# One-hot builds for the looked-up fields moved from the vector engine to the gpsimd queue, merged with the gathers in one precomputed order

A Trainium2 kernel in raw Bass, reviewed for correctness before it was run.

## The reference

~~~python
import numpy as np
import jax
import jax.numpy as jnp
def _softmax(x, axis=-1):
    return jax.nn.softmax(x, axis=axis)
def _gelu(x):
    return jax.nn.gelu(x, approximate=True)
def _silu(x):
    return jax.nn.silu(x)
def _sigmoid(x):
    return jax.nn.sigmoid(x)
def _layernorm(x, axis=-1, eps=1e-05):
    m = jnp.mean(x, axis=axis, keepdims=True)
    v = jnp.var(x, axis=axis, keepdims=True)
    return (x - m) / jnp.sqrt(v + eps)
def _scatter_add(tgt, idx, src, axis=0):
    return tgt.at[idx].add(src)
def _segment_sum(src, seg, n):
    return jax.ops.segment_sum(src, seg, n)
kernel_name = 'mk_dlrm_tower_d1_rec_r8_db6373'
def setup_inputs(seed: int=0):
    np.random.seed(seed)
    _w = jnp.asarray
    def _rec_inputs():
        import jax
        import jax.numpy as jnp
        _tk = jax.random.key(seed)
        dense_ctx = jax.random.normal(jax.random.fold_in(_tk, 190), (2048, 16), jnp.float32)
        ids = jnp.stack([jax.random.randint(jax.random.fold_in(_tk, 200 + f), (2048,), 0, v, jnp.int32) for f, v in enumerate([1000, 12500, 1250, 1250, 12500, 125000, 125000, 125000, 12500, 1250, 1000, 12500, 12500, 12500, 125000, 125000, 1250, 125000, 12500, 12500, 12500, 12500, 1250, 1250, 1000, 12500, 12500, 1250, 1250, 12500, 1000, 12500, 12500, 12500, 1000, 12500, 1250, 1250, 1000, 1000])], axis=1)
        tbl_0 = 0.05 * jax.random.normal(jax.random.fold_in(_tk, 500 + 0), (1000, 32), jnp.float32)
        tbl_1 = 0.05 * jax.random.normal(jax.random.fold_in(_tk, 500 + 1), (12500, 32), jnp.float32)
        tbl_2 = 0.05 * jax.random.normal(jax.random.fold_in(_tk, 500 + 2), (1250, 32), jnp.float32)
        tbl_3 = 0.05 * jax.random.normal(jax.random.fold_in(_tk, 500 + 3), (1250, 32), jnp.float32)
        tbl_4 = 0.05 * jax.random.normal(jax.random.fold_in(_tk, 500 + 4), (12500, 32), jnp.float32)
        tbl_5 = 0.05 * jax.random.normal(jax.random.fold_in(_tk, 500 + 5), (125000, 32), jnp.float32)
        tbl_6 = 0.05 * jax.random.normal(jax.random.fold_in(_tk, 500 + 6), (125000, 32), jnp.float32)
        tbl_7 = 0.05 * jax.random.normal(jax.random.fold_in(_tk, 500 + 7), (125000, 32), jnp.float32)
        tbl_8 = 0.05 * jax.random.normal(jax.random.fold_in(_tk, 500 + 8), (12500, 32), jnp.float32)
        tbl_9 = 0.05 * jax.random.normal(jax.random.fold_in(_tk, 500 + 9), (1250, 32), jnp.float32)
        tbl_10 = 0.05 * jax.random.normal(jax.random.fold_in(_tk, 500 + 10), (1000, 32), jnp.float32)
        tbl_11 = 0.05 * jax.random.normal(jax.random.fold_in(_tk, 500 + 11), (12500, 32), jnp.float32)
        tbl_12 = 0.05 * jax.random.normal(jax.random.fold_in(_tk, 500 + 12), (12500, 32), jnp.float32)
        tbl_13 = 0.05 * jax.random.normal(jax.random.fold_in(_tk, 500 + 13), (12500, 32), jnp.float32)
        tbl_14 = 0.05 * jax.random.normal(jax.random.fold_in(_tk, 500 + 14), (125000, 32), jnp.float32)
        tbl_15 = 0.05 * jax.random.normal(jax.random.fold_in(_tk, 500 + 15), (125000, 32), jnp.float32)
        tbl_16 = 0.05 * jax.random.normal(jax.random.fold_in(_tk, 500 + 16), (1250, 32), jnp.float32)
        tbl_17 = 0.05 * jax.random.normal(jax.random.fold_in(_tk, 500 + 17), (125000, 32), jnp.float32)
        tbl_18 = 0.05 * jax.random.normal(jax.random.fold_in(_tk, 500 + 18), (12500, 32), jnp.float32)
        tbl_19 = 0.05 * jax.random.normal(jax.random.fold_in(_tk, 500 + 19), (12500, 32), jnp.float32)
        tbl_20 = 0.05 * jax.random.normal(jax.random.fold_in(_tk, 500 + 20), (12500, 32), jnp.float32)
        tbl_21 = 0.05 * jax.random.normal(jax.random.fold_in(_tk, 500 + 21), (12500, 32), jnp.float32)
        tbl_22 = 0.05 * jax.random.normal(jax.random.fold_in(_tk, 500 + 22), (1250, 32), jnp.float32)
        tbl_23 = 0.05 * jax.random.normal(jax.random.fold_in(_tk, 500 + 23), (1250, 32), jnp.float32)
        tbl_24 = 0.05 * jax.random.normal(jax.random.fold_in(_tk, 500 + 24), (1000, 32), jnp.float32)
        tbl_25 = 0.05 * jax.random.normal(jax.random.fold_in(_tk, 500 + 25), (12500, 32), jnp.float32)
        tbl_26 = 0.05 * jax.random.normal(jax.random.fold_in(_tk, 500 + 26), (12500, 32), jnp.float32)
        tbl_27 = 0.05 * jax.random.normal(jax.random.fold_in(_tk, 500 + 27), (1250, 32), jnp.float32)
        tbl_28 = 0.05 * jax.random.normal(jax.random.fold_in(_tk, 500 + 28), (1250, 32), jnp.float32)
        tbl_29 = 0.05 * jax.random.normal(jax.random.fold_in(_tk, 500 + 29), (12500, 32), jnp.float32)
        tbl_30 = 0.05 * jax.random.normal(jax.random.fold_in(_tk, 500 + 30), (1000, 32), jnp.float32)
        tbl_31 = 0.05 * jax.random.normal(jax.random.fold_in(_tk, 500 + 31), (12500, 32), jnp.float32)
        tbl_32 = 0.05 * jax.random.normal(jax.random.fold_in(_tk, 500 + 32), (12500, 32), jnp.float32)
        tbl_33 = 0.05 * jax.random.normal(jax.random.fold_in(_tk, 500 + 33), (12500, 32), jnp.float32)
        tbl_34 = 0.05 * jax.random.normal(jax.random.fold_in(_tk, 500 + 34), (1000, 32), jnp.float32)
        tbl_35 = 0.05 * jax.random.normal(jax.random.fold_in(_tk, 500 + 35), (12500, 32), jnp.float32)
        tbl_36 = 0.05 * jax.random.normal(jax.random.fold_in(_tk, 500 + 36), (1250, 32), jnp.float32)
        tbl_37 = 0.05 * jax.random.normal(jax.random.fold_in(_tk, 500 + 37), (1250, 32), jnp.float32)
        tbl_38 = 0.05 * jax.random.normal(jax.random.fold_in(_tk, 500 + 38), (1000, 32), jnp.float32)
        tbl_39 = 0.05 * jax.random.normal(jax.random.fold_in(_tk, 500 + 39), (1000, 32), jnp.float32)
        _rk = jax.random.fold_in(_tk, 7)
        W_top1 = 0.0354441 * jax.random.normal(jax.random.fold_in(_tk, 801), (796, 512), jnp.float32)
        W_top2 = 0.0441942 * jax.random.normal(jax.random.fold_in(_tk, 802), (512, 256), jnp.float32)
        W_top3 = 0.0625 * jax.random.normal(jax.random.fold_in(_tk, 803), (256, 1), jnp.float32)
        b_top1 = jnp.zeros((512,), jnp.float32)
        b_top2 = jnp.zeros((256,), jnp.float32)
        return (dense_ctx, ids, tbl_0, tbl_1, tbl_2, tbl_3, tbl_4, tbl_5, tbl_6, tbl_7, tbl_8, tbl_9, tbl_10, tbl_11, tbl_12, tbl_13, tbl_14, tbl_15, tbl_16, tbl_17, tbl_18, tbl_19, tbl_20, tbl_21, tbl_22, tbl_23, tbl_24, tbl_25, tbl_26, tbl_27, tbl_28, tbl_29, tbl_30, tbl_31, tbl_32, tbl_33, tbl_34, tbl_35, tbl_36, tbl_37, tbl_38, tbl_39, W_top1, b_top1, W_top2, b_top2, W_top3)
    dense_ctx, ids, tbl_0, tbl_1, tbl_2, tbl_3, tbl_4, tbl_5, tbl_6, tbl_7, tbl_8, tbl_9, tbl_10, tbl_11, tbl_12, tbl_13, tbl_14, tbl_15, tbl_16, tbl_17, tbl_18, tbl_19, tbl_20, tbl_21, tbl_22, tbl_23, tbl_24, tbl_25, tbl_26, tbl_27, tbl_28, tbl_29, tbl_30, tbl_31, tbl_32, tbl_33, tbl_34, tbl_35, tbl_36, tbl_37, tbl_38, tbl_39, W_top1, b_top1, W_top2, b_top2, W_top3 = _rec_inputs()
    def _L0_rec_setup():
        import jax, jax.numpy as jnp
        import numpy as np
        NUM_FIELDS = 40
        EMBED_DIM = 32
        BATCH = 512
        NUM_PAIRS = NUM_FIELDS * (NUM_FIELDS - 1) // 2
        key = jax.random.key(seed)
        k1, k2 = jax.random.split(key)
        inputs = jax.random.normal(k1, (BATCH, NUM_FIELDS, EMBED_DIM), dtype=jnp.float32)
        std = (2.0 / (EMBED_DIM + EMBED_DIM)) ** 0.5
        bilinear_matrices = jax.random.normal(k2, (NUM_PAIRS, EMBED_DIM, EMBED_DIM), dtype=jnp.float32) * std
        return {'inputs': inputs, 'bilinear_matrices': bilinear_matrices}
    _L0_rec_all = _L0_rec_setup()
    _L0_rec_in = {k: v for k, v in _L0_rec_all.items() if k in ('bilinear_matrices',)}
    del _L0_rec_all
    return {'dense_ctx': dense_ctx, 'ids': ids, 'tbl_0': tbl_0, 'tbl_1': tbl_1, 'tbl_2': tbl_2, 'tbl_3': tbl_3, 'tbl_4': tbl_4, 'tbl_5': tbl_5, 'tbl_6': tbl_6, 'tbl_7': tbl_7, 'tbl_8': tbl_8, 'tbl_9': tbl_9, 'tbl_10': tbl_10, 'tbl_11': tbl_11, 'tbl_12': tbl_12, 'tbl_13': tbl_13, 'tbl_14': tbl_14, 'tbl_15': tbl_15, 'tbl_16': tbl_16, 'tbl_17': tbl_17, 'tbl_18': tbl_18, 'tbl_19': tbl_19, 'tbl_20': tbl_20, 'tbl_21': tbl_21, 'tbl_22': tbl_22, 'tbl_23': tbl_23, 'tbl_24': tbl_24, 'tbl_25': tbl_25, 'tbl_26': tbl_26, 'tbl_27': tbl_27, 'tbl_28': tbl_28, 'tbl_29': tbl_29, 'tbl_30': tbl_30, 'tbl_31': tbl_31, 'tbl_32': tbl_32, 'tbl_33': tbl_33, 'tbl_34': tbl_34, 'tbl_35': tbl_35, 'tbl_36': tbl_36, 'tbl_37': tbl_37, 'tbl_38': tbl_38, 'tbl_39': tbl_39, 'W_top1': W_top1, 'b_top1': b_top1, 'W_top2': W_top2, 'b_top2': b_top2, 'W_top3': W_top3, 'L0_rec_bilinear_matrices': _L0_rec_in['bilinear_matrices']}
def reference(dense_ctx, ids, tbl_0, tbl_1, tbl_2, tbl_3, tbl_4, tbl_5, tbl_6, tbl_7, tbl_8, tbl_9, tbl_10, tbl_11, tbl_12, tbl_13, tbl_14, tbl_15, tbl_16, tbl_17, tbl_18, tbl_19, tbl_20, tbl_21, tbl_22, tbl_23, tbl_24, tbl_25, tbl_26, tbl_27, tbl_28, tbl_29, tbl_30, tbl_31, tbl_32, tbl_33, tbl_34, tbl_35, tbl_36, tbl_37, tbl_38, tbl_39, W_top1, b_top1, W_top2, b_top2, W_top3, L0_rec_bilinear_matrices):
    import jax
    import jax.numpy as jnp
    def _L0_rec_ref(inputs, bilinear_matrices):
        import jax, jax.numpy as jnp
        import numpy as np
        NUM_FIELDS = 40
        EMBED_DIM = 32
        BATCH = 512
        NUM_PAIRS = NUM_FIELDS * (NUM_FIELDS - 1) // 2
        num_fields = inputs.shape[1]
        iidx, jidx = jnp.triu_indices(num_fields, k=1)
        xi = inputs[:, iidx, :]
        xj = inputs[:, jidx, :]
        out = jnp.einsum('bpd,pde,bpe->bp', xi, bilinear_matrices, xj)
        return out
    e = jnp.stack([tbl_0[ids[:, 0]], tbl_1[ids[:, 1]], tbl_2[ids[:, 2]], tbl_3[ids[:, 3]], tbl_4[ids[:, 4]], tbl_5[ids[:, 5]], tbl_6[ids[:, 6]], tbl_7[ids[:, 7]], tbl_8[ids[:, 8]], tbl_9[ids[:, 9]], tbl_10[ids[:, 10]], tbl_11[ids[:, 11]], tbl_12[ids[:, 12]], tbl_13[ids[:, 13]], tbl_14[ids[:, 14]], tbl_15[ids[:, 15]], tbl_16[ids[:, 16]], tbl_17[ids[:, 17]], tbl_18[ids[:, 18]], tbl_19[ids[:, 19]], tbl_20[ids[:, 20]], tbl_21[ids[:, 21]], tbl_22[ids[:, 22]], tbl_23[ids[:, 23]], tbl_24[ids[:, 24]], tbl_25[ids[:, 25]], tbl_26[ids[:, 26]], tbl_27[ids[:, 27]], tbl_28[ids[:, 28]], tbl_29[ids[:, 29]], tbl_30[ids[:, 30]], tbl_31[ids[:, 31]], tbl_32[ids[:, 32]], tbl_33[ids[:, 33]], tbl_34[ids[:, 34]], tbl_35[ids[:, 35]], tbl_36[ids[:, 36]], tbl_37[ids[:, 37]], tbl_38[ids[:, 38]], tbl_39[ids[:, 39]]], axis=1)
    z = _L0_rec_ref(e, L0_rec_bilinear_matrices)
    z = z.reshape(z.shape[0], -1)
    h = jnp.concatenate([z, dense_ctx], axis=1)
    h = jnp.maximum(h @ W_top1 + b_top1, 0.0)
    h = jnp.maximum(h @ W_top2 + b_top2, 0.0)
    y = h @ W_top3
    return y
_drawn_inputs = setup_inputs
def setup_inputs(seed=0):
    import zlib
    import numpy as np
    out = dict(_drawn_inputs(seed))
    spreads = {'b_top1': (0.0, 0.1), 'b_top2': (0.0, 0.1)}
    factors = {'tbl_0': 3.629,
     'tbl_1': 3.32,
     'tbl_2': 3.452,
     'tbl_3': 3.023,
     'tbl_4': 3.279,
     'tbl_5': 3.19,
     'tbl_6': 3.509,
     'tbl_7': 3.327,
     'tbl_8': 3.081,
     'tbl_9': 2.975,
     'tbl_10': 3.212,
     'tbl_11': 3.587,
     'tbl_12': 3.003,
     'tbl_13': 3.224,
     'tbl_14': 3.284,
     'tbl_15': 3.447,
     'tbl_16': 3.212,
     'tbl_17': 3.227,
     'tbl_18': 3.57,
     'tbl_19': 3.265,
     'tbl_20': 3.078,
     'tbl_21': 3.327,
     'tbl_22': 3.225,
     'tbl_23': 2.947,
     'tbl_24': 3.389,
     'tbl_25': 3.482,
     'tbl_26': 3.159,
     'tbl_27': 3.455,
     'tbl_28': 3.283,
     'tbl_29': 3.203,
     'tbl_30': 3.255,
     'tbl_31': 3.001,
     'tbl_32': 3.357,
     'tbl_33': 3.225,
     'tbl_34': 3.27,
     'tbl_35': 3.161,
     'tbl_36': 3.48,
     'tbl_37': 3.331,
     'tbl_38': 3.479,
     'tbl_39': 3.096}
    for name, (base, spread) in spreads.items():
        noise = np.random.default_rng([zlib.crc32(name.encode()), seed]).standard_normal(out[name].shape)
        drawn = base * np.exp(spread * noise) if base else spread * noise
        out[name] = jnp.asarray(drawn.astype(out[name].dtype))
    for name, factor in factors.items():
        out[name] = (out[name] * factor).astype(out[name].dtype)
    return out
~~~

## The kernel before

This version passed the check below.

~~~python
import numpy as np
import concourse.bass as bass
import concourse.mybir as mybir
from contextlib import ExitStack
F32 = mybir.dt.float32
F16 = mybir.dt.float16
BF16 = mybir.dt.bfloat16
I32 = mybir.dt.int32
ALU = mybir.AluOpType
ACT = mybir.ActivationFunctionType
P = 128
FIELDS, DIM = 40, 32
BATCH, DENSE = 2048, 16
H1, H2 = 512, 256
CF = P // DIM
CHUNKS = FIELDS // CF
PAIRS = FIELDS * (FIELDS - 1) // 2
ROWS = [256, 512, 512, 512, 256]
OFF = [sum(ROWS[:o]) for o in range(len(ROWS))]
BLOCKS = len(ROWS)
NB = max(ROWS)
SUBS = NB // P
assert sum(ROWS) == BATCH
CHUNK_OF_STEP = [CHUNKS - 1 - c for c in range(CHUNKS)]
UNITS = [(a, J) for a in CHUNK_OF_STEP for J in range(CHUNKS - 1, a - 1, -1)]
NU = len(UNITS)
FIRST_UNIT = [UNITS.index((a, CHUNKS - 1)) for a in CHUNK_OF_STEP]
UPT = 8
ZT = (NU + UPT - 1) // UPT
DENSE_SLOT = UPT - 1
assert NU % UPT == UPT - 1 and DENSE == CF * CF
def slot_runs():
    runs = []
    for t in range(ZT):
        ks = range(t * UPT, min(NU, (t + 1) * UPT))
        for a in CHUNK_OF_STEP:
            js = [UNITS[k][1] for k in ks if UNITS[k][0] == a]
            if js:
                first = min(k for k in ks if UNITS[k][0] == a) - t * UPT
                runs.append((t, a, min(js), max(js), first))
    return runs
RUNS = slot_runs()
SLOT = {(a, J): slot + J - lo for _, a, lo, hi, slot in RUNS for J in range(lo, hi + 1)}
def rows_of(k):
    a, J = UNITS[k]
    return range(CF - 1) if a == J else range(CF)
def half_rows(ks, h):
    return [r for r in range(2 * h, 2 * h + 2) if any(r in rows_of(k) for k in ks)]
CYCLES, FIRST_CYCLE = [], []
for _o in range(BLOCKS):
    _k = 0
    FIRST_CYCLE.append(len(CYCLES))
    while _k < NU:
        _ks = [_k]
        while (len(_ks) * ROWS[_o] < NB and _ks[-1] + 1 < NU and (_ks[-1] + 1) % UPT
               and UNITS[_ks[-1] + 1][0] == UNITS[_k][0]):
            _ks.append(_ks[-1] + 1)
        CYCLES.append((_o, _ks))
        _k += len(_ks)
G = len(CYCLES)
FIRST_CYCLE.append(G)
CYCLE_OF = {(o, k): g for g, (o, ks) in enumerate(CYCLES) for k in ks}
def pair(i, j):
    return i * (FIELDS - 1) - i * (i - 1) // 2 + (j - i - 1)
W_WIDTH = [P * (CHUNKS - a) for a in CHUNK_OF_STEP]
W_START = [sum(W_WIDTH[:c]) for c in range(CHUNKS)]
W_COLS = sum(W_WIDTH)
W1_LOADS = []
for _t, _a, _lo, _hi, _slot in RUNS:
    for _i in range(CF * _a, CF * _a + CF):
        _j = max(CF * _lo, _i + 1)
        if _j < CF * _hi + CF:
            W1_LOADS.append((_t, DIM * (_i - CF * _a) + CF * _slot + _j - CF * _lo, pair(_i, _j), CF * _hi + CF - _j))
for _r in range(CF):
    W1_LOADS.append((ZT - 1, DIM * _r + CF * DENSE_SLOT, PAIRS + CF * _r, CF))
MLP_LOADS = len(W1_LOADS) + 4
KC, KP = 10, 125
LOOKED = [36, 37, 38, 39, 0, 2, 3]
GROUPS = [(9, [36, 37, 38, 39]), (0, [0, 2, 3])]
VOCAB = {36: 1250, 37: 1250, 38: 1000, 39: 1000, 0: 1000, 2: 1250, 3: 1250}
GATHERED = [[f for f in range(CF) if CF * a + f not in LOOKED] for a in CHUNK_OF_STEP]
GROUP_OF_STEP = {CHUNK_OF_STEP.index(a): q for q, (a, _) in enumerate(GROUPS)}
MLP_DEPTH = [ZT] * (H1 // P) + [H1 // P] * (H2 // P) + [H2 // P]
RESULTS = len(MLP_DEPTH)
JOBS = [("look", 0, 0)]
MISC_AT = {g: [] for g in range(-1, G)}
def place(job, parts, first, cycles):
    JOBS.append(job)
    for i in range(parts):
        MISC_AT[first + i * cycles // parts].append(job + (i,))
def shares(o):
    found = [(("mlp", o - 1, j), ZT, 7) for j in range(H1 // P)] if o else [(None, 0, 28)]
    found.append((("look", o, 1), KC, 8))
    found += [(("mlp", o - 1, j), MLP_DEPTH[j], w) for j, w in ((4, 4), (5, 4), (6, 1))] if o else [(None, 0, 9)]
    return found + ([(("look", o + 1, 0), KC, 8)] if o + 1 < BLOCKS else [])
for _o in range(BLOCKS):
    _at, _n = 0, FIRST_CYCLE[_o + 1] - FIRST_CYCLE[_o] - 1
    for _job, _parts, _share in shares(_o):
        _cycles = max(1, _share * _n // (NU - 2)) if _job else _share * _n // (NU - 2)
        if _job:
            place(_job, _parts, FIRST_CYCLE[_o] + _at, _cycles)
        _at += _cycles
    assert _at <= _n
for _j in range(RESULTS):
    JOBS.append(("mlp", BLOCKS - 1, _j))
JOB = {job: n for n, job in enumerate(JOBS)}
JOB_PARTS = {job: KC if job[0] == "look" else MLP_DEPTH[job[2]] for job in JOBS}
LOOK_ORDER = [job[1:] for job in JOBS if job[0] == "look"]
LOOK_PART = {(o, q, k): n * KC + k for n, (o, q) in enumerate(LOOK_ORDER) for k in range(KC)}
TURN_AT = {g: [] for g in range(-1, G)}
for _o in range(BLOCKS):
    for _c in range(CHUNKS):
        if GATHERED[_c]:
            TURN_AT[max(-1, CYCLE_OF[(_o, FIRST_UNIT[_c])] - (3 if _o else 2))].append((_o, _c))
TURNS = [t for g in range(-1, G) for t in TURN_AT[g]]
TURN = {t: n for n, t in enumerate(TURNS)}
U_SLOTS = 3
U_USERS = []
for _g in range(-1, G):
    if _g + 1 < G:
        U_USERS += [("half", _g + 1, 0), ("half", _g + 1, 1)]
    U_USERS += [("turn",) + t for t in TURN_AT[_g]]
U_USE = {user: n for n, user in enumerate(U_USERS)}
X_SLOTS, R_SLOTS, P_SLOTS, Z_SLOTS, ONES = 13, 12, 6, 10, 4
def x_slot(o, J):
    return (o * CHUNKS + CHUNK_OF_STEP.index(J)) % X_SLOTS
def turned_with(slot, n):
    return sum((ROWS[o] // P) * len(GATHERED[c]) for o, c in TURNS[:n + 1] if TURN[(o, c)] % R_SLOTS == slot)
BURST, LEAD = 4, 22
BURST_AT = {}
for _o in range(BLOCKS):
    _all = [(n, i) for n, (o, c) in enumerate(TURNS) if o == _o
            for i in range(0, ROWS[o] // P * len(GATHERED[c]), BURST)]
    _len = FIRST_CYCLE[_o + 1] - FIRST_CYCLE[_o]
    for _m, _b in enumerate(_all):
        _turn = next(g for g in TURN_AT if TURNS[_b[0]] in TURN_AT[g])
        BURST_AT[_b] = min(FIRST_CYCLE[_o] + _m * _len // len(_all) - LEAD, _turn - 6)
def dlrm_tower(nc, dense_ctx, ids, tables, W_top1, b_top1, W_top2, b_top2, W_top3, bil, out):
    with ExitStack() as ctx:
        def sb(name, shape, dt=F32):
            return ctx.enter_context(nc.sbuf_tensor(name, shape, dt))
        def ps(name, shape):
            return ctx.enter_context(nc.psum_tensor(name, shape, F32))
        def sem(name):
            return ctx.enter_context(nc.semaphore(name))
        NL = len(LOOKED)
        idx = sb("idx", [P, BATCH // P, FIELDS], I32)
        idx_f = sb("idx_f", [P, BATCH // P, NL])
        idx_T = sb("idx_T", [NL, BATCH], F16)
        idx_wide = [sb(f"idx_wide{q}", [KP, len(fs), NB], F16) for q, (_, fs) in enumerate(GROUPS)]
        row_of = sb("row_of", [P, KC])
        row_of_i = sb("row_of_i", [P, KC], I32)
        tabs = sb("tabs", [P, NL, 3, KC * DIM], BF16)
        ones = sb("ones", [KP, ONES, CF, NB], BF16)
        rows = sb("rows", [P, R_SLOTS, SUBS, CF, DIM])
        x_T = sb("x_T", [P, X_SLOTS, NB])
        W = sb("W", [P, W_COLS])
        prod = sb("prod", [P, P_SLOTS, 2, NB])
        stage = prod[:].rearrange("p s r n -> p (s r n)")[:, 0:NL * KC * DIM].rearrange("p (f n) -> p f n", f=NL)
        rest = prod[:].rearrange("p s r n -> p (s r n)")[:, NL * KC * DIM:2 * NL * KC * DIM].rearrange(
            "p (f n) -> p f n", f=NL)
        z = sb("z", [P, Z_SLOTS, NB])
        W1 = sb("W1", [P, ZT, H1])
        W2 = sb("W2", [P, H1 // P, H2])
        W3 = sb("W3", [P, H2 // P])
        b1 = sb("b1", [P, H1 // P])
        b2 = sb("b2", [P, H2 // P])
        h1 = sb("h1", [P, H1 // P, NB])
        h2 = sb("h2", [P, H2 // P, NB])
        y = sb("y", [1, NB])
        dense = sb("dense", [P, SUBS, CF, DIM])
        ident = sb("ident", [P, P])
        select = sb("select", [P, 2 * DIM - CF])
        idx_rows = nc.dram_tensor("idx_rows", (NL, BATCH), F16).ap()
        U = ps("U", [P, 2 * U_SLOTS, NB])
        bank_z = ps("bank_z", [P, NB])
        misc = ps("misc", [P, NB])
        ids_loaded = sem("ids_loaded")
        W_zeroed, stage_zeroed, W1_zeroed = sem("W_zeroed"), sem("stage_zeroed"), sem("W1_zeroed")
        dense_zeroed, select_zeroed, constants = sem("dense_zeroed"), sem("select_zeroed"), sem("constants")
        ident_made, row_of_made = sem("ident_made"), sem("row_of_made")
        tabs_landed = [sem(f"tabs_landed{q}") for q in range(len(GROUPS))]
        hi_split, rest_made, mid_split, mid_rest_made, low_split = (
            sem("hi_split"), sem("rest_made"), sem("mid_split"), sem("mid_rest_made"), sem("low_split"))
        idx_f_made, idx_T_full, idx_T_made = sem("idx_f_made"), sem("idx_T_full"), sem("idx_T_made")
        idx_stored = sem("idx_stored")
        wide_landed = [sem(f"wide_landed{q}") for q in range(len(GROUPS))]
        row_of_f_made = sem("row_of_f_made")
        ones_made, ones_used = sem("ones_made"), sem("ones_used")
        gathered = [sem(f"gathered{s}") for s in range(R_SLOTS)]
        turned, turn_kept = sem("turned"), sem("turn_kept")
        W_landed = [sem(f"W_landed{c}") for c in range(CHUNKS)]
        mlp_loaded = sem("mlp_loaded")
        U_made, multiplied, summed = sem("U_made"), sem("multiplied"), sem("summed")
        z_kept = sem("z_kept")
        mlp_full, misc_kept = sem("mlp_full"), sem("misc_kept")
        y_stored = sem("y_stored")
        dense_loaded = sem("dense_loaded")
        block = ctx.enter_context(nc.Block())
        def group_cols(q):
            at = LOOKED.index(GROUPS[q][1][0])
            return slice(at, at + len(GROUPS[q][1]))
        def last_use(n):
            o, c = divmod(n, CHUNKS)
            return 2 * (CYCLE_OF[(o, UNITS.index((0, CHUNK_OF_STEP[c])))] + 1)
        @block.sync
        def _(sp):
            sp.dma_start(idx[:], ids.rearrange("(t p) f -> p t f", p=P)).then_inc(ids_loaded, 16)
            def load_W(c):
                for r in range(CF):
                    i = CF * CHUNK_OF_STEP[c] + r
                    if i < FIELDS - 1:
                        sp.dma_start(W[r * DIM:(r + 1) * DIM, W_START[c] + (r + 1) * DIM:W_START[c] + W_WIDTH[c]
                                       ].rearrange("d (j e) -> d j e", e=DIM),
                                     bil[pair(i, i + 1):pair(i, FIELDS - 1) + 1].rearrange("j d e -> d j e")
                                     ).then_inc(W_landed[c], 16)
            def load_tabs(q):
                for f in GROUPS[q][1]:
                    sp.dma_start(stage[0:VOCAB[f] // KC, LOOKED.index(f), :],
                                 tables[f].rearrange("(p k) d -> p (k d)", k=KC)).then_inc(tabs_landed[q], 16)
            def load_wide(o, q):
                if o:
                    sp.wait_ge(ones_made, (LOOK_ORDER.index((o - 1, q)) + 1) * KC)
                sp.dma_start(idx_wide[q][:, :, 0:ROWS[o]],
                             idx_rows[group_cols(q), OFF[o]:OFF[o] + ROWS[o]].partition_broadcast(KP)
                             ).then_inc(wide_landed[q], 16)
            def load_dense(o):
                if o:
                    sp.wait_ge(summed, FIRST_CYCLE[o])
                for t in range(ROWS[o] // P):
                    sp.dma_start(dense[:, t, :, CF * DENSE_SLOT:],
                                 dense_ctx[OFF[o] + t * P:OFF[o] + t * P + P, :].rearrange("p (r s) -> p r s", s=CF)
                                 ).then_inc(dense_loaded, 16)
            def store_y(o):
                sp.wait_ge(misc_kept, JOB[("mlp", o, RESULTS - 1)] + 1)
                sp.dma_start(out[OFF[o]:OFF[o] + ROWS[o], :].rearrange("n o -> o n"), y[0:1, 0:ROWS[o]]
                             ).then_inc(y_stored, 16)
            sp.wait_ge(stage_zeroed, 1)
            load_tabs(0)
            sp.wait_ge(W_zeroed, 1)
            load_W(0)
            load_W(1)
            sp.wait_ge(idx_T_made, 1)
            sp.dma_start(idx_rows[:, :], idx_T[:]).then_inc(idx_stored, 16)
            load_W(2)
            sp.wait_ge(idx_stored, 16)
            load_wide(0, 0)
            load_wide(0, 1)
            load_W(3)
            load_tabs(1)
            sp.wait_ge(dense_zeroed, 1)
            load_dense(0)
            for c in range(4, CHUNKS):
                load_W(c)
            sp.wait_ge(W1_zeroed, 1)
            for t, row, at, n in W1_LOADS:
                sp.dma_start(W1[row:row + n, t, :], W_top1[at:at + n, :]).then_inc(mlp_loaded, 16)
            sp.dma_start(W2[:], W_top2.rearrange("(m p) n -> p m n", p=P)).then_inc(mlp_loaded, 16)
            with nc.allow_non_contiguous_dma(reason="biases and output column, a few values"):
                sp.dma_start(W3[:], W_top3.rearrange("(m p) o -> p (m o)", p=P)).then_inc(mlp_loaded, 16)
                sp.dma_start(b1[:], b_top1.rearrange("(m p) -> p m", p=P)).then_inc(mlp_loaded, 16)
                sp.dma_start(b2[:], b_top2.rearrange("(m p) -> p m", p=P)).then_inc(mlp_loaded, 16)
            load_wide(1, 0)
            load_wide(1, 1)
            for o in range(1, BLOCKS):
                if o + 1 < BLOCKS:
                    load_wide(o + 1, 0)
                load_dense(o)
                if o + 1 < BLOCKS:
                    load_wide(o + 1, 1)
                store_y(o - 1)
            store_y(BLOCKS - 1)
            sp.wait_ge(y_stored, 16 * BLOCKS)
        @block.gpsimd
        def _(pool):
            nc.gpsimd.memset(ident[:], 0.0).then_inc(ident_made, 1)
            nc.gpsimd.iota(row_of_i[:], pattern=[[1, KC]], base=0, channel_multiplier=KC).then_inc(row_of_made, 1)
            pool.wait_ge(ident_made, 1)
            nc.gpsimd.affine_select(out=ident[:], in_=ident[:], compare_op=ALU.not_equal, fill=1.0, base=0,
                                    pattern=[[-1, P]], channel_multiplier=1).then_inc(ident_made, 1)
            pool.wait_ge(ids_loaded, 16)
            for n, (o, c) in enumerate(TURNS):
                if n >= R_SLOTS:
                    pool.wait_ge(turned, n - R_SLOTS + 1)
                for i, f in enumerate(GATHERED[c]):
                    field = CF * CHUNK_OF_STEP[c] + f
                    for t in range(ROWS[o] // P):
                        begun = BURST_AT.get((n, i * (ROWS[o] // P) + t), 0)
                        if begun > 0:
                            pool.wait_ge(summed, begun)
                        nc.gpsimd.indirect_dma_start(
                            out=rows[:, n % R_SLOTS, t, f, :], out_offset=None, in_=tables[field][:, :],
                            in_offset=bass.IndirectOffsetOnAxis(
                                ap=idx[:, OFF[o] // P + t, field:field + 1], axis=0),
                        ).then_inc(gathered[n % R_SLOTS], 16)
        @block.scalar
        def _(act):
            def split_tabs(q):
                cols = group_cols(q)
                act.wait_ge(tabs_landed[q], 16 * len(GROUPS[q][1]))
                nc.scalar.activation(tabs[:, cols, 0, :], stage[:, cols, :], ACT.Copy).then_inc(hi_split, 1)
                act.wait_ge(rest_made, q + 1)
                nc.scalar.activation(tabs[:, cols, 1, :], rest[:, cols, :], ACT.Copy).then_inc(mid_split, 1)
            def keep_z(o, t):
                act.wait_ge(summed, CYCLE_OF[(o, min(NU, t * UPT + UPT) - 1)] + 1)
                at = o * ZT + t
                if at >= Z_SLOTS:
                    before = (at - Z_SLOTS) // ZT
                    act.wait_ge(mlp_full, before * RESULTS + H1 // P)
                nc.scalar.activation(z[:, at % Z_SLOTS, 0:ROWS[o]], bank_z[:, 0:ROWS[o]], ACT.Copy
                                     ).then_inc(z_kept, 1)
            def keep_turn(o, c):
                n, N = TURN[(o, c)], ROWS[o]
                at = 2 * (U_USE[("turn", o, c)] % U_SLOTS)
                if o * CHUNKS + c >= X_SLOTS:
                    act.wait_ge(multiplied, last_use(o * CHUNKS + c - X_SLOTS))
                act.wait_ge(turned, n + 1)
                lo, hi = DIM * GATHERED[c][0], DIM * GATHERED[c][-1] + DIM
                nc.scalar.activation(x_T[lo:hi, x_slot(o, CHUNK_OF_STEP[c]), 0:N], U[lo:hi, at, 0:N], ACT.Copy
                                     ).then_inc(turn_kept, 1)
            def keep_look(o, q):
                N, (J, fs) = ROWS[o], GROUPS[q]
                n = o * CHUNKS + CHUNK_OF_STEP.index(J)
                if n >= X_SLOTS:
                    act.wait_ge(multiplied, last_use(n - X_SLOTS))
                act.wait_ge(ones_used, LOOK_PART[(o, q, KC - 1)] + 1)
                if q == 1:
                    nc.scalar.activation(x_T[0:DIM, x_slot(o, J), 0:N], misc[0:DIM, 0:N], ACT.Copy)
                    last = nc.scalar.activation(x_T[2 * DIM:, x_slot(o, J), 0:N], misc[2 * DIM:, 0:N], ACT.Copy)
                else:
                    last = nc.scalar.activation(x_T[:, x_slot(o, J), 0:N], misc[:, 0:N], ACT.Copy)
                last.then_inc(misc_kept, 1)
            def keep_mlp(o, j, bank):
                N = ROWS[o]
                act.wait_ge(mlp_full, o * RESULTS + j + 1)
                if j < H1 // P:
                    done = nc.scalar.activation(h1[:, j, 0:N], bank[:, 0:N], ACT.Relu, bias=b1[:, j:j + 1])
                elif j < RESULTS - 1:
                    m = j - H1 // P
                    done = nc.scalar.activation(h2[:, m, 0:N], bank[:, 0:N], ACT.Relu, bias=b2[:, m:m + 1])
                else:
                    if o:
                        act.wait_ge(y_stored, o * 16)
                    done = nc.scalar.activation(y[0:1, 0:N], bank[0:1, 0:N], ACT.Copy)
                done.then_inc(misc_kept, 1)
            act.wait_ge(idx_T_full, 1)
            nc.scalar.activation(idx_T[:], U[0:NL, 0:BATCH // NB, :].rearrange("p b n -> p (b n)"), ACT.Copy
                                 ).then_inc(idx_T_made, 1)
            split_tabs(0)
            keep_look(0, 0)
            split_tabs(1)
            for g in range(-1, G + 1):
                if g >= 1:
                    o, ks = CYCLES[g - 1]
                    if ks[-1] % UPT == UPT - 1 or ks[-1] == NU - 1:
                        keep_z(o, ks[-1] // UPT)
                if g == G:
                    break
                for kind, o, j, i in MISC_AT[g]:
                    if i == JOB_PARTS[(kind, o, j)] - 1:
                        if kind == "look":
                            keep_look(o, j)
                        else:
                            keep_mlp(o, j, misc)
                for o, c in TURN_AT[g]:
                    keep_turn(o, c)
            for j in range(RESULTS):
                keep_mlp(BLOCKS - 1, j, misc if j == 0 else U[:, j - 1, :])
        @block.vector
        def _(dve):
            nc.vector.memset(stage[:], 0.0).then_inc(stage_zeroed, 1)
            for c in range(CHUNKS):
                zero = nc.vector.memset(W[:, W_START[c]:W_START[c] + P], 0.0)
            zero.then_inc(W_zeroed, 1)
            dve.wait_ge(ids_loaded, 16)
            nc.vector.tensor_copy(idx_f[:, :, 0:4], idx[:, :, 36:40])
            nc.vector.tensor_copy(idx_f[:, :, 4:5], idx[:, :, 0:1])
            nc.vector.tensor_copy(idx_f[:, :, 5:7], idx[:, :, 2:4]).then_inc(idx_f_made, 1)
            dve.wait_ge(row_of_made, 1)
            nc.vector.tensor_copy(row_of[:], row_of_i[:]).then_inc(row_of_f_made, 1)
            nc.vector.memset(dense[:], 0.0).then_inc(dense_zeroed, 1)
            nc.vector.memset(select[:], 0.0).then_inc(select_zeroed, 1)
            dve.wait_ge(select_zeroed, 1)
            for s in range(CF):
                at = CF * (UPT - 1) + s
                last = nc.vector.memset(select[s * DIM:(s + 1) * DIM, at:at + 1], 1.0)
            last.then_inc(constants, 1)
            def split_tabs(q):
                cols = group_cols(q)
                dve.wait_ge(hi_split, q + 1)
                nc.vector.tensor_tensor(rest[:, cols, :], stage[:, cols, :], tabs[:, cols, 0, :], ALU.subtract
                                        ).then_inc(rest_made, 1)
                dve.wait_ge(mid_split, q + 1)
                nc.vector.tensor_tensor(tabs[:, cols, 2, :], rest[:, cols, :], tabs[:, cols, 1, :], ALU.subtract
                                        ).then_inc(low_split, 1)
            def one_hot(o, q, k):
                N, fs = ROWS[o], GROUPS[q][1]
                n = LOOK_PART[(o, q, k)]
                if k == 0:
                    dve.wait_ge(wide_landed[q], 16 * (o + 1))
                if n >= ONES:
                    dve.wait_ge(ones_used, n - ONES + 1)
                nc.vector.tensor_scalar(ones[:, n % ONES, 0:len(fs), 0:N], idx_wide[q][:, :, 0:N],
                                        row_of[0:KP, k:k + 1], None, ALU.is_equal).then_inc(ones_made, 1)
            def multiply(g, h):
                o, ks = CYCLES[g]
                N, R = ROWS[o], len(half_rows(ks, h))
                at = 2 * (U_USE[("half", g, h)] % U_SLOTS)
                if 2 * g + h >= P_SLOTS:
                    dve.wait_ge(summed, (2 * g + h - P_SLOTS) // 2 + 1)
                dve.wait_ge(U_made, 2 * g + h + 1)
                slots = [x_slot(o, UNITS[k][1]) for k in ks]
                m = 0
                while m < len(ks):
                    n = 1
                    while m + n < len(ks) and slots[m + n] == slots[m] + n:
                        n += 1
                    last = nc.vector.tensor_tensor(
                        prod[:, (2 * g + h) % P_SLOTS, 0:R, m * N:(m + n) * N].rearrange("p r (m n) -> p r m n", m=n),
                        U[:, at:at + R, m * N:(m + n) * N].rearrange("p r (m n) -> p r m n", m=n),
                        x_T[:, slots[m]:slots[m] + n, 0:N].unsqueeze(1).to_broadcast([P, R, n, N]), ALU.mult)
                    m += n
                last.then_inc(multiplied, 1)
            split_tabs(0)
            dve.wait_ge(row_of_f_made, 1)
            for k in range(KC):
                one_hot(0, 0, k)
            nc.vector.memset(W1[:], 0.0).then_inc(W1_zeroed, 1)
            split_tabs(1)
            dve.wait_ge(low_split, len(GROUPS))
            for g in range(G):
                multiply(g, 0)
                multiply(g, 1)
                for kind, o, q, k in MISC_AT.get(g + 1, []):
                    if kind == "look":
                        one_hot(o, q, k)
        @block.tensor
        def _(pe):
            def look(o, q, k):
                N, (J, fs) = ROWS[o], GROUPS[q]
                n, job = LOOK_PART[(o, q, k)], JOB[("look", o, q)]
                if k == 0 and job:
                    pe.wait_ge(misc_kept, job)
                if o == 0 and k == 0:
                    pe.wait_ge(low_split, q + 1)
                pe.wait_ge(ones_made, n + 1)
                for part in range(3):
                    for s, field in enumerate(fs):
                        f = field - CF * J
                        last = nc.tensor.matmul(misc[f * DIM:(f + 1) * DIM, 0:N],
                                                tabs[0:KP, LOOKED.index(field), part, k * DIM:(k + 1) * DIM],
                                                ones[:, n % ONES, s, 0:N],
                                                start=(k == 0 and part == 0), stop=(k == KC - 1 and part == 2),
                                                skip_group_check=True)
                last.then_inc(ones_used, 1)
            def wait_U(user):
                n = U_USE[user]
                if n >= U_SLOTS:
                    prior = U_USERS[n - U_SLOTS]
                    if prior[0] == "half":
                        pe.wait_ge(multiplied, 2 * prior[1] + prior[2] + 1)
                    else:
                        pe.wait_ge(turn_kept, TURN[prior[1:]] + 1)
                return 2 * (n % U_SLOTS)
            def turn(o, c):
                n = TURN[(o, c)]
                at = wait_U(("turn", o, c))
                pe.wait_ge(gathered[n % R_SLOTS], 16 * turned_with(n % R_SLOTS, n))
                for t in range(ROWS[o] // P):
                    for f in GATHERED[c]:
                        last = nc.tensor.matmul(U[f * DIM:(f + 1) * DIM, at, t * P:(t + 1) * P],
                                                rows[:, n % R_SLOTS, t, f, :], ident[:], start=True, stop=True,
                                                skip_group_check=True)
                last.then_inc(turned, 1)
            def project(g):
                o, ks = CYCLES[g]
                N, a = ROWS[o], UNITS[ks[0]][0]
                c = CHUNK_OF_STEP.index(a)
                if ks[0] == FIRST_UNIT[c]:
                    if GATHERED[c]:
                        pe.wait_ge(turn_kept, TURN[(o, c)] + 1)
                    if c in GROUP_OF_STEP:
                        pe.wait_ge(misc_kept, JOB[("look", o, GROUP_OF_STEP[c])] + 1)
                    if o == 0:
                        pe.wait_ge(W_landed[c], 16 * (CF if c else CF - 1))
                first = wait_U(("half", g, 0))
                second = wait_U(("half", g, 1))
                for h, at in enumerate((first, second)):
                    for m, k in enumerate(ks):
                        at_W = W_START[c] + (UNITS[k][1] - a) * P
                        for r in half_rows(ks, h):
                            last = nc.tensor.matmul(U[:, at + r % 2, m * N:(m + 1) * N],
                                                    W[r * DIM:(r + 1) * DIM, at_W:at_W + P],
                                                    x_T[r * DIM:(r + 1) * DIM, x_slot(o, a), 0:N],
                                                    start=True, stop=True, skip_group_check=True)
                    last.then_inc(U_made, 1)
            def sum_up(g):
                o, ks = CYCLES[g]
                N, t = ROWS[o], ks[0] // UPT
                if ks[0] % UPT == 0 and g:
                    pe.wait_ge(z_kept, o * ZT + t)
                pe.wait_ge(multiplied, 2 * g + 2)
                for m, k in enumerate(ks):
                    slot = SLOT[UNITS[k]]
                    sel = select[:, CF * (UPT - 1 - slot):CF * (UPT - 1 - slot) + DIM]
                    for r in rows_of(k):
                        users = [q for q in range(t * UPT, min(NU, t * UPT + UPT)) if r in rows_of(q)]
                        last = nc.tensor.matmul(bank_z[r * DIM:(r + 1) * DIM, 0:N], sel,
                                                prod[:, (2 * g + r // 2) % P_SLOTS, r % 2, m * N:(m + 1) * N],
                                                start=(k == users[0]), stop=(k == users[-1] and t < ZT - 1),
                                                skip_group_check=True)
                if ks[-1] == NU - 1:
                    pe.wait_ge(dense_loaded, 16 * sum(ROWS[:o + 1]) // P)
                    for h in range(N // P):
                        for r in range(CF):
                            last = nc.tensor.matmul(bank_z[r * DIM:(r + 1) * DIM, h * P:(h + 1) * P],
                                                    dense[:, h, r, :], ident[:], start=False, stop=True,
                                                    skip_group_check=True)
                last.then_inc(summed, 1)
            def mlp(o, j, t, bank):
                N, depth = ROWS[o], MLP_DEPTH[j]
                if o == 0 and j == 0 and t == 0:
                    pe.wait_ge(mlp_loaded, 16 * MLP_LOADS)
                if j == 0:
                    pe.wait_ge(z_kept, o * ZT + t + 1)
                for q in range(CF if j < RESULTS - 1 else 1):
                    if j < H1 // P:
                        lhs = W1[:, t, j * P + q * DIM:j * P + (q + 1) * DIM]
                        rhs = z[:, (o * ZT + t) % Z_SLOTS, 0:N]
                    elif j < RESULTS - 1:
                        m = j - H1 // P
                        lhs = W2[:, t, m * P + q * DIM:m * P + (q + 1) * DIM]
                        rhs = h1[:, t, 0:N]
                    else:
                        lhs, rhs = W3[:, t:t + 1], h2[:, t, 0:N]
                    res = bank[q * DIM:(q + 1) * DIM, 0:N] if j < RESULTS - 1 else bank[0:1, 0:N]
                    last = nc.tensor.matmul(res, lhs, rhs, start=(t == 0), stop=(t == depth - 1),
                                            skip_group_check=True)
                if t == depth - 1:
                    last.then_inc(mlp_full, 1)
            pe.wait_ge(ident_made, 2)
            pe.wait_ge(idx_f_made, 1)
            for t in range(BATCH // P):
                last = nc.tensor.matmul(U[0:NL, t // SUBS, t % SUBS * P:(t % SUBS + 1) * P], idx_f[:, t, :], ident[:],
                                        start=True, stop=True, skip_group_check=True)
            last.then_inc(idx_T_full, 1)
            for k in range(KC):
                look(0, 0, k)
            pe.wait_ge(constants, 1)
            for g in range(-1, G):
                if g + 1 < G:
                    project(g + 1)
                if g >= 1:
                    sum_up(g - 1)
                for kind, o, j, i in MISC_AT[g]:
                    if kind == "look":
                        look(o, j, i)
                    else:
                        if i == 0:
                            pe.wait_ge(misc_kept, JOB[(kind, o, j)])
                        mlp(o, j, i, misc)
                for o, c in TURN_AT[g]:
                    turn(o, c)
            sum_up(G - 1)
            o, n = BLOCKS - 1, JOB[("mlp", BLOCKS - 1, 0)]
            pe.wait_ge(misc_kept, n)
            for t in range(ZT):
                for j in range(H1 // P):
                    mlp(o, j, t, misc if j == 0 else U[:, j - 1, :])
            for t in range(H1 // P):
                pe.wait_ge(misc_kept, n + t + 1)
                for j in (4, 5):
                    mlp(o, j, t, U[:, j - 1, :])
            for t in range(H2 // P):
                pe.wait_ge(misc_kept, n + 4 + t + 1)
                mlp(o, 6, t, U[:, 5, :])
def kernel(**inputs):
    import concourse.bacc as bacc
    from concourse.bass_utils import run_bass_kernel_spmd
    nc = bacc.Bacc("TRN2", target_bir_lowering=False, num_devices=1)
    arrays, args = {}, {}
    for name, value in inputs.items():
        a = np.ascontiguousarray(value)
        arrays["in_" + name] = a
        args[name] = nc.dram_tensor("in_" + name, a.shape, mybir.dt.from_np(a.dtype), kind="ExternalInput").ap()
    out = nc.dram_tensor("out_y", (BATCH, 1), F32, kind="ExternalOutput").ap()
    dlrm_tower(nc, args["dense_ctx"], args["ids"], [args[f"tbl_{f}"] for f in range(FIELDS)], args["W_top1"],
               args["b_top1"], args["W_top2"], args["b_top2"], args["W_top3"], args["L0_rec_bilinear_matrices"], out)
    r = run_bass_kernel_spmd(nc, [arrays], core_ids=[0])
    return r.results[0]["out_y"]
~~~

## The change

The change takes the steady-state one-hot comparisons off the vector engine, which is busy with the PSUM multiplies, and gives them to gpsimd. A static list, `POOL_ORDER`, interleaves bursts of four gathers with one-hot parts, each part placed three cycles ahead of the matmul that uses it. The earlier pacing of the gathers by waits on `summed` is replaced by this order. The first lookup, block 0 group 0, stays on the vector engine because it belongs to the prologue.

~~~diff
--- before.py
+++ after.py
@@ -134,8 +134,11 @@
     _len = FIRST_CYCLE[_o + 1] - FIRST_CYCLE[_o]
     for _m, _b in enumerate(_all):
         _turn = next(g for g in TURN_AT if TURNS[_b[0]] in TURN_AT[g])
         BURST_AT[_b] = min(FIRST_CYCLE[_o] + _m * _len // len(_all) - LEAD, _turn - 6)
+POOL_ORDER = [(at, ("gather",) + b) for b, at in BURST_AT.items()]
+POOL_ORDER += [(g - 3, ("ones",) + job[1:]) for g in MISC_AT for job in MISC_AT[g] if job[0] == "look"]
+POOL_ORDER = [what for _, what in sorted(POOL_ORDER, key=lambda p: p[0])]
 def dlrm_tower(nc, dense_ctx, ids, tables, W_top1, b_top1, W_top2, b_top2, W_top3, bil, out):
     with ExitStack() as ctx:
         def sb(name, shape, dt=F32):
             return ctx.enter_context(nc.sbuf_tensor(name, shape, dt))
@@ -278,22 +281,34 @@
             pool.wait_ge(ident_made, 1)
             nc.gpsimd.affine_select(out=ident[:], in_=ident[:], compare_op=ALU.not_equal, fill=1.0, base=0,
                                     pattern=[[-1, P]], channel_multiplier=1).then_inc(ident_made, 1)
             pool.wait_ge(ids_loaded, 16)
-            for n, (o, c) in enumerate(TURNS):
-                if n >= R_SLOTS:
+            def one_hot(o, q, k):
+                N, fs = ROWS[o], GROUPS[q][1]
+                n = LOOK_PART[(o, q, k)]
+                if k == 0:
+                    pool.wait_ge(wide_landed[q], 16 * (o + 1))
+                if n >= ONES:
+                    pool.wait_ge(ones_used, n - ONES + 1)
+                nc.gpsimd.tensor_scalar(ones[:, n % ONES, 0:len(fs), 0:N], idx_wide[q][:, :, 0:N],
+                                        row_of[0:KP, k:k + 1], None, ALU.is_equal).then_inc(ones_made, 1)
+            def gather(n, first):
+                (o, c), R = TURNS[n], ROWS[TURNS[n][0]] // P
+                if first == 0 and n >= R_SLOTS:
                     pool.wait_ge(turned, n - R_SLOTS + 1)
-                for i, f in enumerate(GATHERED[c]):
+                for i in range(first, min(first + BURST, R * len(GATHERED[c]))):
+                    f, t = GATHERED[c][i // R], i % R
                     field = CF * CHUNK_OF_STEP[c] + f
-                    for t in range(ROWS[o] // P):
-                        begun = BURST_AT.get((n, i * (ROWS[o] // P) + t), 0)
-                        if begun > 0:
-                            pool.wait_ge(summed, begun)
-                        nc.gpsimd.indirect_dma_start(
-                            out=rows[:, n % R_SLOTS, t, f, :], out_offset=None, in_=tables[field][:, :],
-                            in_offset=bass.IndirectOffsetOnAxis(
-                                ap=idx[:, OFF[o] // P + t, field:field + 1], axis=0),
-                        ).then_inc(gathered[n % R_SLOTS], 16)
+                    nc.gpsimd.indirect_dma_start(
+                        out=rows[:, n % R_SLOTS, t, f, :], out_offset=None, in_=tables[field][:, :],
+                        in_offset=bass.IndirectOffsetOnAxis(
+                            ap=idx[:, OFF[o] // P + t, field:field + 1], axis=0),
+                    ).then_inc(gathered[n % R_SLOTS], 16)
+            for kind, *what in POOL_ORDER:
+                if kind == "gather":
+                    gather(*what)
+                else:
+                    one_hot(*what)
         @block.scalar
         def _(act):
             def split_tabs(q):
                 cols = group_cols(q)
@@ -430,11 +445,8 @@
             dve.wait_ge(low_split, len(GROUPS))
             for g in range(G):
                 multiply(g, 0)
                 multiply(g, 1)
-                for kind, o, q, k in MISC_AT.get(g + 1, []):
-                    if kind == "look":
-                        one_hot(o, q, k)
         @block.tensor
         def _(pe):
             def look(o, q, k):
                 N, (J, fs) = ROWS[o], GROUPS[q]
~~~

## The check

The check is the build for the chip, then a run in the instruction-level simulator with its race detector on. The run must end, and the outputs must be finite and agree with the reference within bounds. The ways it can end:

A. it passes
B. a data race: two accesses to the same memory (SBUF, PSUM or DRAM) that nothing orders, a PSUM bank conflict among them
C. a semaphore race: a wait that different increments can meet, or an increment or clear that is not ordered with a wait and can change what the wait sees
D. deadlock or hang: instructions wait on each other for ever, whether the build finds the cycle, the simulator stops, or the run times out
E. NaN or inf turns up in an output or on the way
F. wrong values: finite, but they differ from the reference by more than the check allows
G. a read of memory that was never written or still holds another tile's data, or an access out of bounds
H. the build refuses the kernel: no space, an operand or instruction that the hardware rules do not allow, or a check of the builder such as low-precision accumulation
I. the chip stops the program with an error

## The review, before the run

**`ones_made`, the riskiest place.** Before the change, only the vector engine incremented it, so count n+1 meant that part n was written. Now the vector engine makes parts 0..9, the prologue loop `one_hot(0, 0, k)`, and gpsimd makes parts 10..99.

The first gpsimd part is (0,1,0), n = 10. Its guards are `pool.wait_ge(wide_landed[q], 16 * (o + 1))` and `pool.wait_ge(ones_used, n - ONES + 1)`, which is `ones_used >= 7`. Seven looks used proves that vector parts 0..6 are done. It proves nothing about parts 7, 8 and 9, which the vector engine may start at `ones_used >= 4, 5, 6`.

So gpsimd part 10 can raise `ones_made` to 8 before vector part 7 has finished. The tensor engine's `pe.wait_ge(ones_made, n + 1)` for look 7 asks for 8. It can be met by vector part 7 or by gpsimd part 10. If the latter, the matmul reads `ones` slot 3 early. Parts 11 and 12 wait for 8 and 9 and have the same hole. Part 13 waits for `ones_used >= 10` and is the first one safely ordered.

`load_wide(1, 0)` has the same weakness: its wait `ones_made >= 10` can count gpsimd parts while vector part 9 still reads `idx_wide[0]`.

**Does something earlier in the gpsimd queue close the gap?** Block 0 has 32 cycles. Look (0,1) sits at g = 16..19, so its keys are 13..16. Ahead of key 13 come the 17 bursts of block 0 (keys up to 8) and block 1 bursts at 10, 11 and 13. These belong to turns 0..9. The only cross-engine wait in `gather` is `pool.wait_ge(turned, n - R_SLOTS + 1)`, for n >= 12. Turn 12 has key 30, after all of look (0,1). The old `summed` waits are gone. `wide_landed[1]` comes from the sync queue after `idx_stored` and does not depend on parts 7..9. Nothing closes the gap.

In simulated time about 78 gathers precede part 10, so the vector parts probably finish first and the values would be right. The order is still not enforced by any semaphore.

**`ones` slots.** Part 10 writes slot 2, last read by look 6. Parts 7, 8 and 9 use slots 3, 0 and 1. Write after read is covered by `ones_used`, provided the `ones_made` counts mean what they say.

**`row_of`.** gpsimd does not wait on `row_of_f_made`, but `ones_used >= 7` follows seven vector parts that come after that wait. Safe.

**`idx_wide` later on.** From load (1,1) on, the final part counted is a gpsimd part in `LOOK_ORDER`. Once the prologue handoff is ordered, these counts are right.

**Gathers.** Keys rise within each block and across blocks (8 to 10, 63 to 65, 118 to 120, 173 to 175). Bursts therefore stay in turn order and `first == 0` comes first. `i // R, i % R` reproduces the old field and tile loops. `gathered` totals are unchanged, and slot reuse is guarded by `turned`.

**Deadlock.** A gather for turn n waits for turn n-12, which lies many cycles before its key (n = 21: key 85, turn at 30; n = 44: key 205, turn at 160). Each gather key is at most its turn minus 6, so one-hots ahead of it serve looks at or before that turn minus 3. The sync queue's `load_wide` waits need only earlier parts. No cycle found.

**Operands.** The comparison is fp16 against an fp32 `[P, 1]` scalar, bf16 out, all in SBUF. The Trainium skill's GPSIMD Engine Reference bars that engine from PSUM, and none is touched here. Indices up to 1249 are exact in fp16. A small build risk remains for this opcode on gpsimd.

**Consecutive gpsimd work.** The same skill page says consecutive Pool instructions do not order its cores against each other. No one-hot reads what an earlier gpsimd instruction wrote, and a `ones` slot that gpsimd writes again is guarded by `ones_used`, so this is harmless.

The place that deserves the least trust is the handoff of `ones_made` from the vector engine to gpsimd at parts 7..12.

Chances: A 21%, B 8%, C 61%, D 2%, E 1%, F 1%, G 1%, H 4%, I 1%.

Forecast: C.

## The result

The version failed with a semaphore race.

~~~text
SemaphoreRace: Pool (I-471) increments semaphore 123:ones_made from 10 to 11 and is not ordered after PE (I-3913)'s wait for it >= 8, which can be met by DVE (I-2421) (incremented it to 8) and also by this update: on hardware the wait may pass after either.
~~~

## The repair

A later version passed the same check. Against the failing version:

~~~diff
--- before.py
+++ after.py
@@ -189,7 +189,7 @@
         idx_stored = sem("idx_stored")
         wide_landed = [sem(f"wide_landed{q}") for q in range(len(GROUPS))]
         row_of_f_made = sem("row_of_f_made")
-        ones_made, ones_used = sem("ones_made"), sem("ones_used")
+        first_ones_made, ones_made, ones_used = sem("first_ones_made"), sem("ones_made"), sem("ones_used")
         gathered = [sem(f"gathered{s}") for s in range(R_SLOTS)]
         turned, turn_kept = sem("turned"), sem("turn_kept")
         W_landed = [sem(f"W_landed{c}") for c in range(CHUNKS)]
@@ -222,8 +222,10 @@
                     sp.dma_start(stage[0:VOCAB[f] // KC, LOOKED.index(f), :],
                                  tables[f].rearrange("(p k) d -> p (k d)", k=KC)).then_inc(tabs_landed[q], 16)
             def load_wide(o, q):
-                if o:
-                    sp.wait_ge(ones_made, (LOOK_ORDER.index((o - 1, q)) + 1) * KC)
+                if o == 1 and q == 0:
+                    sp.wait_ge(first_ones_made, KC)
+                elif o:
+                    sp.wait_ge(ones_made, LOOK_ORDER.index((o - 1, q)) * KC)
                 sp.dma_start(idx_wide[q][:, :, 0:ROWS[o]],
                              idx_rows[group_cols(q), OFF[o]:OFF[o] + ROWS[o]].partition_broadcast(KP)
                              ).then_inc(wide_landed[q], 16)
@@ -416,7 +418,7 @@
                 if n >= ONES:
                     dve.wait_ge(ones_used, n - ONES + 1)
                 nc.vector.tensor_scalar(ones[:, n % ONES, 0:len(fs), 0:N], idx_wide[q][:, :, 0:N],
-                                        row_of[0:KP, k:k + 1], None, ALU.is_equal).then_inc(ones_made, 1)
+                                        row_of[0:KP, k:k + 1], None, ALU.is_equal).then_inc(first_ones_made, 1)
             def multiply(g, h):
                 o, ks = CYCLES[g]
                 N, R = ROWS[o], len(half_rows(ks, h))
@@ -455,7 +457,10 @@
                     pe.wait_ge(misc_kept, job)
                 if o == 0 and k == 0:
                     pe.wait_ge(low_split, q + 1)
-                pe.wait_ge(ones_made, n + 1)
+                if n < KC:
+                    pe.wait_ge(first_ones_made, n + 1)
+                else:
+                    pe.wait_ge(ones_made, n - KC + 1)
                 for part in range(3):
                     for s, field in enumerate(fs):
                         f = field - CF * J
~~~

## Which parts matter

Each of these was run through the same check:

- only the part of the repair at lines 192 to 192 (from `ones_made, ones_used = sem("ones_made"), sem("ones_used")`) of the failing version: failed with a semaphore race, as before
- the repair without its part at lines 225 to 226 (from `if o:`) of the failing version: passed the check
- the repair without its part at lines 419 to 419 (from `row_of[0:KP, k:k + 1], None, ALU.is_equal).then_inc(ones_made, 1)`) of the failing version: deadlocked ("DeadlockException: Deadlock detected! / simulate(): machine quiescent with 66 timeline(s) still parked — deadlock: /   core 0 I-110: parked on SemWait { wait: SyncWait { sync_type: semaphore, id: 103, ant_name: Some("W1_zeroed"), wait_mode: sem_ge_imm, wait_value: Some(1), wait_reg: None }, receive_overhead_ns: 0 }")
- the repair without its part at lines 458 to 458 (from `pe.wait_ge(ones_made, n + 1)`) of the failing version: deadlocked ("DeadlockException: Deadlock detected! / simulate(): machine quiescent with 66 timeline(s) still parked — deadlock: /   core 0 I-110: parked on SemWait { wait: SyncWait { sync_type: semaphore, id: 103, ant_name: Some("W1_zeroed"), wait_mode: sem_ge_imm, wait_value: Some(1), wait_reg: None }, receive_overhead_ns: 0 }")

## Why

**The fault.** `ones_made` gained a second incrementing engine. The vector prologue `for k in range(KC): one_hot(0, 0, k)` still raises it for parts 0 to 9, and the new gpsimd `one_hot` raises it for parts 10 onward. The tensor engine still waits with `pe.wait_ge(ones_made, n + 1)`, which treats the count as if parts always finished in number order.

**The message, step by step.**
- The gpsimd increment "from 10 to 11" is the engine's first one on this semaphore: every later gpsimd part waits for `ones_used >= 8` or more, and so comes after look 7's wait. It belongs to part n = 10, which is (0, 1, 0).
- The tensor wait for `>= 8` is look n = 7.
- Before part 10, gpsimd waits for `wide_landed[1]` and for `ones_used >= n - ONES + 1`, which is 7. Seven looks used puts part 10 after looks 0 to 6 only.
- Look 7's wait may therefore still be pending when part 10 finishes. The count can reach 8 through vector part 7 or, with seven vector parts done, through gpsimd part 10.

The printed 10 shows that all vector increments came first in this simulation. Nothing in the code forces that order. The removed `summed` waits are gone from the gpsimd queue, and its remaining `turned` wait starts at turn 12, whose key sorts after all of look (0, 1).

By the same count, parts 11 and 12 (waiting for 8 and 9) are unordered against the later prologue waits. Part 13 waits for 10 and is ordered. The sync queue's `ones_made >= 10` before `load_wide(1, 0)` is covered by another wait: `sp.wait_ge(W1_zeroed, 1)` stands before it, and the `memset` that raises `W1_zeroed` follows all ten prologue one-hots in the vector queue. The tool names only the tensor wait.

**What cures it.** Three edits work together.
- The new semaphore `first_ones_made` is declared. Alone it fails with the same race.
- The vector `one_hot` increments `first_ones_made`.
- `look` waits on `first_ones_made` for `n < KC` and otherwise on `ones_made >= n - KC + 1`.

Each semaphore then has one incrementing engine whose parts run in order, so a count names one particular set of finished parts. This is a real cure and not only a way to silence the checker.

The last two edits must go together, as both deadlocked runs show. Both printed lines show a wait on `W1_zeroed`, which only the sync queue waits on. The increment comes from the vector engine's `memset(W1[:], 0.0)`, which stands after the prologue one-hots.
- **Without the vector edit:** the vector engine stops before part 4 at `ones_used >= 1`. The tensor engine stops earlier, in look 0, at `first_ones_made >= 1`, which nothing increments.
- **Without the tensor edit:** the tensor engine stops in look 0 at `ones_made >= 1`. Only gpsimd now raises that, and its part 10 waits for seven looks. The vector engine again stops before part 4.

**What is not needed.** The `load_wide` edit can be left out: that run passed. With `ones_made` counting only gpsimd parts, the old threshold waits for one more lookup than necessary. For `load_wide(1, 0)` it waits for (0, 1) in place of (0, 0). That is still safe, because the last of those ten parts needs `ones_used >= 16`, and each later wait asks only for lookups whose index loads stand earlier in the sync queue. The edit restores the earlier release point; whether this gains time was not shown.

**Not settled.** No run shows the wrong order occurring.

## On a chip

Possibly: if gpsimd finished part 10 before vector part 7, look 7 could read `ones` slot 3 while it still held part 3's one-hot or was being overwritten, and the looked-up embeddings could be silently wrong. This rests on the code and on the Trainium skill's "Trainium Architecture — The Big Picture", which says the engines run in parallel and synchronize only through semaphores. Some 78 gathers stand ahead of part 10 in the gpsimd queue, so the bad order may be rare, and nothing shown measures it.

## The review in hindsight

The review was right in letter, semaphore and place. The deciding step was listing who increments `ones_made` after the change and putting numbers on the first gpsimd part: "`ones_used >= 7`. Seven looks used proves that vector parts 0..6 are done. It proves nothing about parts 7, 8 and 9". From that it named look 7's wait for 8 as one that either engine could meet, which is the wait and the pair of engines in the tool's message.

It then looked for an ordering elsewhere in the gpsimd queue: the keys ahead of part 10, the `turned` wait that first applies at turn 12, and `wide_landed[1]`. It found none before deciding. It also kept the likely timing, with the vector parts finishing first, apart from what the semaphores enforce. The printed "from 10 to 11" agrees with that timing, and the check failed all the same.

Its remark on `load_wide(1, 0)` was wrong: `sp.wait_ge(W1_zeroed, 1)` stands earlier in the sync queue, and the vector engine raises `W1_zeroed` after its prologue one-hots, part 9 among them. The forecast did not depend on that remark. Its finding of no deadlock was not contradicted: the tool reported the race, and the repaired version, with the same gpsimd order, passed.

## What to carry to other kernels

When part of a numbered stream of work moves to another engine, list every engine that now increments the stream's semaphore. For each threshold wait on the shared counter, check whether the new engine's increment can stand in for one that the wait means to count, or whether something orders it after that increment or after the wait. With a ring of S slots, the slot-reuse wait of the first part after the handoff leaves the last S - 1 parts before it uncovered. One semaphore per incrementing engine was the repair here, and the increment and the matching wait had to be moved together: moving only one of them deadlocked.
